# A change to a kernel

A Trainium2 kernel in raw Bass. Each change is traced through the code before it is run; then its result is given, and at the end why.

## The inputs

The reference program's inputs, by name, type and shape:

~~~text
x: float32 [32, 32, 512]
cond_128: float32 [32, 128]
fside_S_0: float32 [32]
L0_cond_weight: float32 [32, 8, 9]
L0_cond_c_weight: float32 [32, 128]
L0_ffn_gate_w: float32 [512, 8]
L0_ffn_up_w: float32 [512, 1024]
L0_ffn_down_w: float32 [1024, 512]
L0_ffn_fc1_w: float32 [512, 256]
L0_ffn_fc2_w: float32 [256, 512]
L0_ffn_expert_w: float32 [256, 256]
L0_ffn_ln_gamma: float32 [512]
L0_ffn_ln_beta: float32 [512]
L1_cond_W0: float32 [128, 128]
L1_cond_b0: float32 [128]
L1_cond_W1: float32 [128, 128]
L1_cond_b1: float32 [128]
L1_cond_W2: float32 [128, 8]
L1_cond_b2: float32 [8]
L1_cond_weight: float32 [8, 32, 32, 1]
L1_cond_bias_k: float32 [8, 32]
L1_ffn_W: float32 [512, 512]
L1_ffn_b: float32 [512]
L1_ffn_Wq: float32 [256, 512]
L1_ffn_Wk: float32 [256, 512]
L1_ffn_A: float32 [8, 16, 512]
L1_ffn_Bm: float32 [8, 512, 16]
~~~

## The kernel

This version passes the check below. Parts that the changes do not touch are left out, as marked.

~~~python
import math
from contextlib import ExitStack
import concourse.bass as bass
from concourse import mybir
F32 = mybir.dt.float32
F32R = mybir.dt.float32r
ALU = mybir.AluOpType
ACT = mybir.ActivationFunctionType
AX_X = mybir.AxisListType.X
P = 128
BANK = 512
def bass_adaln_ffn(
    nc: bass.Bass,
    x: bass.AP,
    cond_128: bass.AP,
    fside_S_0: bass.AP,
    L0_cond_weight: bass.AP,
    L0_cond_c_weight: bass.AP,
    L0_ffn_gate_w: bass.AP,
    L0_ffn_up_w: bass.AP,
    L0_ffn_down_w: bass.AP,
    L0_ffn_fc1_w: bass.AP,
# ... lines 23 to 41 left out
):
    N, C, L = x.shape
    CD = cond_128.shape[1]
    INT = L0_ffn_up_w.shape[1]
    LAT = L0_ffn_fc1_w.shape[1]
    NE = L0_ffn_gate_w.shape[1]
    KT = L0_cond_weight.shape[2]
    CG = L0_cond_weight.shape[1]
    KE, CHID = L1_cond_W2.shape[1], L1_cond_W0.shape[1]
    E, R, _ = L1_ffn_A.shape
    DK = L1_ffn_Wq.shape[0] // E
    EPS = 1e-5
    SPT = P // C
    TILES = N // SPT
    HALVES = 2
    TPH = TILES // HALVES
    NPH = N // HALVES
    TOKH = TPH * P
    PH = L // P
    IC = INT // P
    LC = LAT // P
    G = C // CG
    QW = E * DK
    HH = E * R // 2
    EH = E // 2
    QKW = QW + HH
    NWIN = 3
    XW = P + 2
    NR = 3
    SCALE = 1.0 / math.sqrt(DK)
    assert L == BANK and TOKH == BANK and PH == 4 and C == 32 and KT == 9 and 2 * QKW == 640
    xt_dram = x.rearrange("(t s) c l -> (s c) t l", s=SPT)
    out_dram = out.rearrange("(t s) c l -> (s c) t l", s=SPT)
    ctx_rows = nc.dram_tensor("ctx_rows", [TPH * CG, SPT * G], F32, kind="Internal").ap()
    xph_rows = nc.dram_tensor("xph_rows", [PH, C, SPT, TPH, P], F32, kind="Internal").ap()
    mix_rows = nc.dram_tensor("mix_rows", [N, C], F32, kind="Internal").ap()
    sum_rows = nc.dram_tensor("sum_rows", [HALVES, P, TPH], F32, kind="Internal").ap()
    with ExitStack() as ctx:
        def sb(name, shape, dt=F32, scope=ctx):
            return scope.enter_context(nc.sbuf_tensor(name, shape, dt))
        def sem(name):
            return ctx.enter_context(nc.semaphore(name))
        PS = ctx.enter_context(nc.psum_tensor("PS", [P, 8, BANK], F32))
        D = [PS[:, b, :] for b in range(4)]
        U = [PS[:, 4, :], PS[:, 5, :]]
        M = [PS[:, 6, :], PS[:, 7, :]]
        QK = [(U[0], U[1]), (M[0], M[1])]
# ... lines 89 to 92 left out
        X = sb("X", [P, TILES, L])
        XS = sb("XS", [P, NPH, XW])
# ... lines 95 to 114 left out
        BD = big[:, 1].rearrange("p (t q) -> p t q", q=P)
# ... lines 116 to 128 left out
        qk_raw = sb("qk_raw", [P, PH, 2, QW])
# ... lines 130 to 142 left out
            def se(name, shape):
                return sb(name, shape, F32, early)
# ... lines 145 to 247 left out
        s_AGp = sem("s_AGp")
        s_agg = sem("s_agg")
# ... lines 250 to 257 left out
        s_dn = sem("s_dn")
        s_wgt = sem("s_wgt")
        s_wgh = sem("s_wgh")
        s_wg = sem("s_wg")
# ... lines 262 to 324 left out
        NG = 2 * PH + 2
        def wg_src(g):
            if g < PH:
                return qk_raw[:, g]
            if g < 2 * PH:
                return w_raw[:, g - PH]
            return a_raw.rearrange("p c (a q) -> p c a q", a=2) if g == 2 * PH else b_raw
        def wg_dst(g, hi):
            if g < PH:
                return (qkT_hi if hi else qkT_lo)[:, g, :, 0:QW]
            if g < 2 * PH:
                return (wT_hi if hi else wT_lo)[:, g - PH]
            if g == 2 * PH:
                return (qkT_hi if hi else qkT_lo)[:, :, :, QW:QKW]
            return (bT_hi if hi else bT_lo)[:]
        def wg_turned(g):
            flat = fc_raw[:].rearrange("p a b -> p (a b)") if g < G0 else qk_raw[:].rearrange("p c a q -> p (c a q)")
            n = (fc_raw.shape[1] * fc_raw.shape[2] if g < G0 else PH * L) // L
            v = flat[:, g % n * L:(g % n + 1) * L]
            if g < PH:
                return v.rearrange("p (a q) -> p a q", a=2)
            return v.rearrange("p (c a q) -> p c a q", c=PH, a=2) if g == 2 * PH else v
        def groups_after(h, c):
            if h == 0:
                return {6: [0, 1], 7: [2, 3]}.get(c, [])
            return {4: [G0], 5: [G0 + 1, G0 + 2], 6: [G0 + 3, G0 + 4], 7: [G0 + 5]}.get(c, [])
        def conv_bank(T):
            return ((U[0], U[1], D[2], D[3]), (U[0], U[1], M[0], M[1]))[T // TPH][T % TPH]
        def mix_bank(T):
            return (M[T] if T < 2 else D[T % TPH]).rearrange("p (c t) -> p c t", c=PH)
        def last_half(i):
            return (D[(TILES - 1) % TPH], D[0])[i][:, i * L // 2:(i + 1) * L // 2]
        def bcast_mid(ap, n):
            return ap.unsqueeze(1).broadcast_to([ap.shape[0], n, *ap.shape[1:]])
        def down_done(eng, i):
            h, c = divmod(i, IC)
            if c == IC - 1:
                eng.wait_ge(s_ffn, TPH * (h + 1))
            else:
                eng.wait_ge(s_down, h * (IC - 1) + c + 1)
        XPARTS = [(0, 1), (1, 2), (2, TPH), (TPH, TILES)]
        XV = [10, 10, 10, 10]
        def xs_ready(T, s):
            if T < 3:
                v, a = 3 * T, 2 * T
                return [[(xs_v, v + 1)], [(xs_v, v + 2)], [(xs_v, v + 3), (xs_a, a + 1)], [(xs_a, a + 2)]][s]
            return []
        def phases(t):
            return wide.rearrange("p j (t m) -> p j t m", t=TPH)[:, :, t], \
                X[:, TPH + t, :].rearrange("p (m j) -> p j m", j=PH)
        def of_sample(buf, s):
            return buf.rearrange("m p (t s o) -> m s p t o", t=TPH, s=SPT)[:, s]
        def phase_copy(eng, s, j, t0, t1):
            src = X[C * s:C * (s + 1), t0:t1, :].rearrange("p t (m j) -> p t m j", j=PH)[:, :, :, j]
            a, b = t0 % TPH, (t1 - 1) % TPH + 1
            dst = XS[C * j:C * (j + 1), a * SPT:b * SPT, 1:1 + P]\
                .rearrange("p (t s) m -> p t s m", s=SPT)[:, :, s]
            if eng is nc.vector:
                return nc.vector.tensor_copy(dst, src)
            return nc.scalar.activation(dst, src, ACT.Copy)
        @block.sync
        def _(sp):
            def load_x(i):
                t0, t1 = XPARTS[i]
                sp.dma_start(X[:, t0:t1, :], xt_dram[:, t0:t1, :]).then_inc(ld_x[i], 16)
# ... lines 390 to 430 left out
            def load_blocks(dst, w, sem_):
                wv = w.rearrange("(j c) (p a r) -> a p c j r", c=C, p=PH, r=C)
                for a in range(PH):
                    for p in range(PH):
                        sp.dma_start(dst[C * a:C * (a + 1), p].rearrange("c (j r) -> c j r", r=C), wv[a, p])\
                            .then_inc(sem_, 16)
# ... lines 437 to 475 left out
        def _(pool):
# ... lines 477 to 512 left out
            def split_dn(c):
                pool.wait_ge(s_dnh, c + 1)
                nc.gpsimd.tensor_tensor(dn_lo[:, c, :], dn_raw[:, c, :], dn_hi[:, c, :].bitcast(F32),
                                        ALU.subtract).then_inc(s_dn, 1)
            split_dn(0)
            def add_beta(T):
                if T == 0:
                    pool.wait_ge(ld_gb, 32)
                if T % TPH == 0:
                    pool.wait_ge(xs_v, 9 + T // TPH)
                    pool.wait_ge(xs_a, 6 + T // TPH)
                nc.gpsimd.tensor_tensor(X[:, T, :], X[:, T, :], rowb[:], ALU.add).then_inc(s_xb, 1)
            def norm_scale(T):
                t = T % TPH
                pool.wait_ge(s_mv, T + 1)
                if T >= TPH:
                    pool.wait_ge(s_x1, T - TPH + 1)
                nc.gpsimd.tensor_scalar(ve[:, t:t + 1], mv[:, t, 1:2], EPS, 1.0, ALU.add, ALU.mult)\
                    .then_inc(s_ve, 1)
                pool.wait_ge(s_ve, T + 1)
                nc.gpsimd.tensor_tensor(rstd[:, t:t + 1], ve[:, t:t + 1], nhalf[:], ALU.pow).then_inc(s_rstd, 1)
            def add_bias(h):
                for t in range(TPH):
                    T = h * TPH + t
                    pool.wait_ge(s_yp, T + 1)
                    nc.gpsimd.tensor_tensor(X[:, T, :], X[:, T, :], rowb[:], ALU.add).then_inc(s_x1b, 1)
            def group_split(g):
                pool.wait_ge(s_wgh, g + 1)
                nc.gpsimd.tensor_tensor(wg_dst(g, False), wg_turned(g), wg_dst(g, True).bitcast(F32), ALU.subtract)\
                    .then_inc(s_wg, 1)
            for c in range(1, IC):
                split_dn(c)
                if c == 3:
                    pool.wait_ge(ld_wgrp, 16 * G * PH)
                    nc.gpsimd.tensor_copy(wgrp_op.rearrange("k a (o p) -> k a p o", p=PH),
                                          wgrp.rearrange("k a (p o) -> k a p o", p=PH)).then_inc(s_wgrp, 1)
                if 3 <= c < 3 + TPH:
                    add_beta(c - 3)
                for g in groups_after(0, c):
                    group_split(g)
            for T in range(TPH):
                norm_scale(T)
            pool.wait_ge(s_conv, TILES)
            nc.gpsimd.memset(BD, 0.0).then_inc(s_zero, 1)
            pool.wait_ge(s_zero, 3)
            pool.wait_ge(s_agg, 2)
            for s in range(SPT):
                if s:
                    pool.wait_ge(s_BD, s)
                nc.gpsimd.tensor_copy(BD[C * s:C * (s + 1), :, C * s:C * (s + 1)],
                                      agg.rearrange("p o (t s) -> p s t o", s=SPT)[:, s]).then_inc(s_BD, 1)
            pool.wait_ge(s_BD, SPT)
            for T in range(TPH, TILES):
                add_beta(T)
            for g in range(G0, NG):
                group_split(g)
            for T in range(TPH, TILES):
                norm_scale(T)
            pool.wait_ge(ld_b, 16)
            add_bias(0)
            add_bias(1)
        @block.scalar
        def _(act):
            act.dma_start(wc_nat[:], L0_cond_weight).then_inc(ld_wc, 16)
            act.dma_start(cc_nat[N:N + C], L0_cond_c_weight).then_inc(ld_c, 16)
            act.wait_ge(s_ones, 1)
            nc.scalar.activation(ones_r[:], ones[:], ACT.Copy).then_inc(s_ones, 1)
            def shift_copies(i):
                act.wait_ge(ld_x[i], 16)
                for q in range(XV[i], SPT * PH):
                    s, j = divmod(q, PH)
                    last = phase_copy(nc.scalar, s, j, *XPARTS[i])
                    if i < 3 and q == 11:
                        last.then_inc(xs_a, 1)
                    if i == 0 and q == 11:
                        for a in range(NWIN):
                            act.wait_ge(s_wcT, a + 1)
                            nc.scalar.activation(wconv[:, a], wc_bank[a][:, 0:P], ACT.Copy).then_inc(s_wconv, 1)
                last.then_inc(xs_a, 1)
            def split_up(c):
                act.wait_ge(ld_up[c // (IC // 2)], 16)
                nc.scalar.activation(up_hi[:, c], up_raw[:, :, c * P:(c + 1) * P], ACT.Copy).then_inc(s_uph, 1)
            def split_dn(c):
                act.wait_ge(ld_dn[c // (IC // 2)], 16)
                nc.scalar.activation(dn_hi[:, c, :], dn_raw[:, c, :], ACT.Copy).then_inc(s_dnh, 1)
            def split_H(T):
                t = T % TPH
                hs = slice(t * P, (t + 1) * P)
                if T < TPH:
                    act.wait_ge(s_conv, T + 1)
                    nc.scalar.activation(H_hi[:, :, hs].rearrange("m p (n o) -> m p n o", o=C),
                                         conv_bank(T).rearrange("m (n p o) -> m p n o", n=SPT, p=PH),
                                         ACT.Copy).then_inc(s_Hh, 1)
                    return
                act.wait_ge(s_conv, T + 1)
                nc.scalar.activation(of_sample(H_hi[:], t), conv_bank(T).rearrange("m (t p o) -> m p t o", t=TPH, p=PH),
                                     ACT.Copy).then_inc(s_Hh, 1)
            def up_relu(i):
                act.wait_ge(s_upp, i + 1)
                if i == 0:
                    act.wait_ge(s_rowsp, 1)
                if i:
                    act.wait_ge(s_sq, i)
                nc.scalar.activation(relu[:], U[i % 2], ACT.Relu).then_inc(s_relu, 1)
            def up_split(i):
                act.wait_ge(s_sq, i + 1)
                if i >= NR:
                    down_done(act, i - NR)
                nc.scalar.activation(R_hi[i % NR], U[i % 2], ACT.Copy).then_inc(s_Rh, 1)
            def store_sums(h):
                act.wait_ge(s_sum, h + 1)
                act.dma_start(sum_rows[h], ssum[:]).then_inc(s_sumw, 16)
            def spread_sums(h):
                act.wait_ge(s_sumw, 16 * (h + 1))
                if h:
                    act.wait_ge(s_lats, LC)
                act.dma_start(sbc[:], sum_rows[h].rearrange("p t -> (p t)").partition_broadcast(P)).then_inc(s_sb, 16)
            def gate_copy(h):
                act.wait_ge(s_gT, h + 1)
                if h:
                    act.wait_ge(s_gp, h)
                else:
                    act.wait_ge(s_fc2, 1)
                nc.scalar.activation(glog, M[0][0:2 * NE, :], ACT.Copy).then_inc(s_gTs, 1)
            def lat_split(n):
                act.wait_ge(s_lats, n + 1)
                nc.scalar.activation(lat_hi[:, n % LC], M[(n + 1) % LC], ACT.Copy).then_inc(s_lath, 1)
            def group_split(g):
                act.wait_ge(s_wgt, g + 1)
                nc.scalar.activation(wg_dst(g, True), wg_turned(g), ACT.Copy).then_inc(s_wgh, 1)
            for i in range(3):
                shift_copies(i)
            act.wait_ge(s_exTp, 1)
            nc.scalar.activation(exT_hi.rearrange("p c m -> p (c m)"), D[1], ACT.Copy).then_inc(s_exTh, 1)
            split_up(0)
            split_H(0)
            split_H(1)
            split_H(2)
            split_H(3)
            split_up(1)
            act.wait_ge(ld_gate, 16)
            act.wait_ge(s_gatez, 1)
            nc.scalar.activation(gate_hl[:, :, 0:NE], gate[:], ACT.Copy).then_inc(s_gateh, 1)
            split_up(2)
            for i in range(LC):
                act.wait_ge(s_E2p, i + 1)
                nc.scalar.activation(ex_hi[:, i, :], D[i], ACT.Copy).then_inc(s_E2h, 1)
            act.wait_ge(ld_fc, 16)
            nc.scalar.activation(fc_hi[:], fc_raw[:], ACT.Copy).then_inc(s_fch, 1)
            split_up(3)
            split_up(4)
            def hidden(i):
                act.wait_ge((s_c1p, s_c2p)[i], 1)
                nc.scalar.activation((h1, h2)[i], M[0][:, 0:N], ACT.Gelu, bias=(b0, b1)[i])\
                    .then_inc((s_c1, s_c2)[i], 1)
            def exp_att():
                act.wait_ge(s_att, 3)
                nc.scalar.activation(att[:, 2, :], att[:, 1, :], ACT.Exp, accum_out=att[:, 3, 0:1]).then_inc(s_aexp, 1)
            def split_wk():
                act.wait_ge(ld_wk, 48)
                act.wait_ge(s_down, 3)
                nc.scalar.activation(wk3, wk, ACT.Copy).then_inc(s_wkh, 1)
            def copy_attT():
                act.wait_ge(s_aTp, 1)
                nc.scalar.activation(attT3[:], M[0][0:96, 0:N], ACT.Copy).then_inc(s_aT, 1)
                nc.scalar.activation(attT2[:], M[0][0:KE, 0:N], ACT.Copy).then_inc(s_aT, 1)
            for h in range(HALVES):
                i0 = h * IC
                if h:
                    act.wait_ge(s_grp, 1)
                    act.wait_ge(s_B0, 16)
                    for s in range(SPT):
                        nc.scalar.activation(wide[:, 0, s * P:(s + 1) * P], conv_bank(TPH)[:, s * P:(s + 1) * P],
                                             ACT.Identity, bias=bctx[:, s, 0:1]).then_inc(s_ga, 1)
                    for s in range(SPT):
                        split_H(TPH + s)
                up_relu(i0)
                if h == 0:
                    gate_copy(h)
                    up_split(i0)
                else:
                    up_split(i0)
                    gate_copy(h)
                up_relu(i0 + 1)
                if h == 0:
                    split_dn(0)
                store_sums(h)
                up_split(i0 + 1)
                spread_sums(h)
                if h == 0:
                    act.wait_ge(ld_x[3], 16)
                    nc.scalar.activation(*phases(2), ACT.Copy)
                    nc.scalar.activation(*phases(3), ACT.Copy).then_inc(xs_a, 1)
                    split_up(5)
                up_relu(i0 + 2)
                up_split(i0 + 2)
                for n in range(LC):
                    if h == 0:
                        split_dn(1 + n)
                        split_up(6 + n)
                    lat_split(h * LC + n)
                for c in range(3, IC):
                    if h == 0:
                        if c == 7:
                            copy_attT()
                        split_dn(c)
                        if c == 4:
                            hidden(0)
                    up_relu(i0 + c)
                    up_split(i0 + c)
                    if h == 0 and c == 4:
                        hidden(1)
                        split_wk()
                    if h == 0 and c == 5:
                        exp_att()
                    for g in groups_after(h, c):
                        group_split(g)
            def y_split(T):
                t = T % TPH
                act.wait_ge(s_yb, T + 1)
                nc.scalar.activation(H_hi[:, :, t * P:(t + 1) * P],
                                     mix_bank(T), ACT.Copy).then_inc(s_Yh, 1)
            def q_copy(T):
                act.wait_ge(s_qkp, T + 1)
                if T:
                    act.wait_ge(s_pr, T)
                nc.scalar.activation(qs[:], QK[T % 2][0][:, 0:QW], ACT.Copy).then_inc(s_q, 1)
            def exp_scores(T):
                act.wait_ge(s_nmx, T + 1)
                nc.scalar.activation(sm[:, T % 2, 2, :], sm[:, T % 2, 0, :], ACT.Exp, scale=SCALE,
                                     bias=sm[:, T % 2, 1, 1:2], accum_out=sm[:, T % 2, 3, 0:1]).then_inc(s_e, 1)
            def hw_split(T):
                act.wait_ge(s_hwp, T + 1)
                if T >= 2:
                    act.wait_ge(s_res, T - 1)
                nc.scalar.activation(hwT_hi[:, T % 2], QK[T % 2][0][:, 0:P], ACT.Copy).then_inc(s_hwh, 1)
            y_split(0)
            y_split(1)
            q_copy(0)
            exp_scores(0)
            q_copy(1)
            hw_split(0)
            y_split(2)
            exp_scores(1)
            y_split(3)
            for T in range(1, TILES - 3):
                q_copy(T + 1)
                hw_split(T)
                exp_scores(T + 1)
                y_split(T + 3)
            _, b, c, d = range(TILES - 4, TILES)
            hw_split(b)
            q_copy(c)
            exp_scores(c)
            q_copy(d)
            exp_scores(d)
            hw_split(c)
            hw_split(d)
            act.wait_ge(s_fin, TILES + 1)
            act.dma_start(out_dram[:, d, L // 2:L], X[:, d, L // 2:L]).then_inc(s_out, 16)
        @block.vector
        def _(dve):
            def shift_copies(i):
                dve.wait_ge(ld_x[i], 16)
                for q in range(XV[i]):
                    s, j = divmod(q, PH)
                    last = phase_copy(nc.vector, s, j, *XPARTS[i])
                    if i < 3 and q in (3, 7):
                        last.then_inc(xs_v, 1)
                last.then_inc(xs_v, 1)
            def split_up(c):
                dve.wait_ge(s_uph, c + 1)
                nc.vector.tensor_tensor(up_lo[:, c], up_raw[:, :, c * P:(c + 1) * P], up_hi[:, c].bitcast(F32),
                                        ALU.subtract).then_inc(s_up, 1)
            def split_H(T):
                t = T % TPH
                dve.wait_ge(s_Hh, T + 1)
                hs = slice(t * P, (t + 1) * P)
                if T < TPH:
                    nc.vector.tensor_tensor(H_lo[:, :, hs].rearrange("m p (n o) -> m p n o", o=C),
                                            conv_bank(T).rearrange("m (n p o) -> m p n o", n=SPT, p=PH),
                                            H_hi[:, :, hs].bitcast(F32).rearrange("m p (n o) -> m p n o", o=C),
                                            ALU.subtract).then_inc(s_H, 1)
                    return
                nc.vector.tensor_tensor(of_sample(H_lo[:], t),
                                        conv_bank(T).rearrange("m (t p o) -> m p t o", t=TPH, p=PH),
                                        of_sample(H_hi[:].bitcast(F32), t), ALU.subtract).then_inc(s_H, 1)
            def gate_sum(h):
                dve.wait_ge(s_gp, h + 1)
                parts = M[1][:, 0:TPH * 2 * NE].rearrange("p (t v e) -> p t e v", t=TPH, v=2)
                nc.vector.reduce_sum(logit[:], parts, AX_X).then_inc(s_logit, 1)
                dve.wait_ge(s_logit, h + 1)
                for t in range(TPH):
                    last = nc.vector.max(top[:, t], logit[:, t])
                last.then_inc(s_top, 1)
                dve.wait_ge(s_top, h + 1)
                if h:
                    dve.wait_ge(s_sumw, 16 * h)
                nc.vector.tensor_tensor(ssum[:].unsqueeze(2), top[:, :, 0:1], top[:, :, 1:2], ALU.add)\
                    .then_inc(s_sum, 1)
            def up_square(i):
                dve.wait_ge(s_relu, i + 1)
                nc.vector.tensor_tensor(U[i % 2], U[i % 2], relu[:], ALU.mult).then_inc(s_sq, 1)
            def up_split(i):
                dve.wait_ge(s_Rh, i + 1)
                nc.vector.tensor_tensor(R_lo[i % NR], U[i % 2], R_hi[i % NR].bitcast(F32),
                                        ALU.subtract).then_inc(s_R, 1)
            def lat_scale(n):
                dve.wait_ge(s_latp, n + 1)
                dve.wait_ge(s_sb, 16 * (n // LC + 1))
                b = M[(n + 1) % LC].rearrange("m (t q) -> m t q", t=TPH)
                nc.vector.tensor_tensor(b, b, sbc[:].rearrange("m (q t) -> m t q", t=TPH), ALU.mult).then_inc(s_lats, 1)
            def lat_split(n):
                dve.wait_ge(s_lath, n + 1)
                nc.vector.tensor_tensor(lat_lo[:, n % LC], M[(n + 1) % LC], lat_hi[:, n % LC].bitcast(F32),
                                        ALU.subtract).then_inc(s_lat, 1)
            def turn_group(g):
                if g == 0:
                    dve.wait_ge(ld_qk, 16 * 2 * PH * PH)
                    dve.wait_ge(s_fc, 1)
                    dve.wait_ge(s_dn, IC // 2)
                elif g == G0:
                    dve.wait_ge(ld_w, 16 * PH * PH)
                    dve.wait_ge(s_BD, SPT)
                    dve.wait_ge(s_dn, IC)
                elif g == 2 * PH:
                    dve.wait_ge(ld_ab, 16 * (PH * PH + E))
                if 2 <= g < G0:
                    dve.wait_ge(s_wg, g - 1)
                elif g >= 2 * G0:
                    dve.wait_ge(s_wg, g - G0 + 1)
                nc.vector.transpose(wg_turned(g), wg_src(g)).then_inc(s_wgt, 1)
            def norm_stats(T):
                dve.wait_ge(s_ffn, T + 1)
                nc.vector.bn_stats(st6[:, T % 2], D[T % TPH]).then_inc(s_bn, 1)
                dve.wait_ge(s_bn, T + 1)
                if T >= TPH:
                    dve.wait_ge(s_ve, T - TPH + 1)
                nc.vector.bn_aggr(mv[:, T % TPH], st6[:, T % 2]).then_inc(s_mv, 1)
                dve.wait_ge(s_mv, T + 1)
                if T == 0:
                    dve.wait_ge(ld_gb, 32)
                nc.vector.scalar_tensor_tensor(D[T % TPH], D[T % TPH], mv[:, T % TPH, 0:1], gamma[:],
                                               ALU.subtract, ALU.mult).then_inc(s_cen, 1)
            def norm_apply(T):
                dve.wait_ge(s_rstd, T + 1)
                dve.wait_ge(s_cen, T + 1)
                dve.wait_ge(s_xb, T + 1)
                nc.vector.scalar_tensor_tensor(X[:, T, :], D[T % TPH], rstd[:, T % TPH:T % TPH + 1], X[:, T, :],
                                               ALU.mult, ALU.add).then_inc(s_x1, 1)
            nc.vector.memset(ones[:], 1.0).then_inc(s_ones, 1)
            dve.wait_ge(ld_wc, 16)
            dve.wait_ge(s_zero, 1)
            dve.wait_ge(s_gmask, 3)
            nc.vector.tensor_tensor(
                wc_pad[0:C, PH - 1:PH - 1 + KT, :].rearrange("p k (g i) -> p k g i", g=G),
                wc_nat[:].rearrange("p i k -> p k i").unsqueeze(2).broadcast_to([C, KT, G, CG]),
                gmask[:].unsqueeze(1).unsqueeze(3).broadcast_to([C, KT, G, CG]), ALU.mult).then_inc(s_wcp, 1)
            for i in range(3):
                shift_copies(i)
            dve.wait_ge(s_cTp, 1)
            nc.vector.tensor_copy(cT[:], bcast_mid(M[0][:, 0:N], 4))
            nc.vector.tensor_copy(cwT[:], M[0][:, N:N + C]).then_inc(s_cT, 1)
            dve.wait_ge(ld_fc2, 16)
            nc.vector.tensor_copy(fc2_hi, fc2[:]).then_inc(s_fc2h, 1)
            dve.wait_ge(s_fc2h, 1)
            nc.vector.tensor_tensor(fc2_lo, fc2[:], fc2_hi.bitcast(F32), ALU.subtract).then_inc(s_fc2, 1)
            dve.wait_ge(ld_fs, 16)
            dve.wait_ge(s_ctxp, 1)
            nc.vector.tensor_tensor(rows[:], M[0][0:2 * N, 64:64 + C], fsb[:], ALU.add).then_inc(s_ctx, 1)
            dve.wait_ge(s_ctx, 1)
            nc.vector.tensor_copy(rows_hl[:], rows[:]).then_inc(s_ctx, 1)
            dve.wait_ge(s_ctx, 2)
            nc.vector.tensor_tensor(rows_hl[N:2 * N], rows[N:2 * N], rows_hl[N:2 * N].bitcast(F32),
                                    ALU.subtract).then_inc(s_ctx, 1)
            dve.wait_ge(s_ctx, 3)
            dve.wait_ge(s_turn2, 3)
            nc.vector.tensor_tensor(fold, bcast_mid(rows_hl[:].bitcast(F32), N // 2),
                                    turn2[:, 0:N // 2].unsqueeze(2).broadcast_to([2 * N, N // 2, C]), ALU.mult)\
                .then_inc(s_rows, 1)
            dve.wait_ge(s_exTh, 1)
            nc.vector.tensor_tensor(exT_lo.rearrange("p c m -> p (c m)"), D[1],
                                    exT_hi.rearrange("p c m -> p (c m)").bitcast(F32), ALU.subtract).then_inc(s_exT, 1)
            split_up(0)
            split_H(0)
            split_H(1)
            split_H(2)
            split_H(3)
            split_up(1)
            dve.wait_ge(s_gateh, 1)
            nc.vector.tensor_tensor(gate_hl[:, :, NE:2 * NE], gate[:], gate_hl[:, :, 0:NE].bitcast(F32),
                                    ALU.subtract).then_inc(s_gate, 1)
            split_up(2)
            def split_E2():
                dve.wait_ge(s_E2p, LC)
                for i in range(LC):
                    dve.wait_ge(s_E2h, i + 1)
                    nc.vector.tensor_tensor(ex_lo[:, i, :], D[i], ex_hi[:, i, :].bitcast(F32),
                                            ALU.subtract).then_inc(s_E2, 1)
            def att_scores():
                dve.wait_ge(s_lgp, 1)
                nc.vector.tensor_tensor(att[:, 0, :], M[0][0:N, 0:KE], b2, ALU.add).then_inc(s_att, 1)
                dve.wait_ge(s_att, 1)
                nc.vector.reduce_max(att[:, 3, 1:2], att[:, 0, :], AX_X).then_inc(s_att, 1)
                dve.wait_ge(s_att, 2)
                nc.vector.tensor_scalar(att[:, 1, :], att[:, 0, :], att[:, 3, 1:2], None, ALU.subtract)\
                    .then_inc(s_att, 1)
            def att_weights():
                dve.wait_ge(s_aexp, 1)
                nc.vector.reciprocal(att[:, 3, 2:3], att[:, 3, 0:1]).then_inc(s_att, 1)
                dve.wait_ge(s_att, 4)
                dve.wait_ge(s_att3, 1)
                nc.vector.tensor_scalar(att3[:, :, 0:KE], bcast_mid(att[:, 2, :], 3), att[:, 3, 2:3], None, ALU.mult)\
                    .then_inc(s_att, 1)
            def split_wk():
                dve.wait_ge(s_wkh, 1)
                nc.vector.tensor_tensor(wk3[32:64], wk[32:64], wk3[32:64].bitcast(F32), ALU.subtract).then_inc(s_wk, 1)
            def split_attT():
                dve.wait_ge(s_aT, 1)
                nc.vector.tensor_tensor(attT3[64:96], M[0][64:96, 0:N], attT3[64:96].bitcast(F32),
                                        ALU.subtract).then_inc(s_aTl, 1)
            def copy_aggb():
                dve.wait_ge(s_aggbp, 1)
                nc.vector.tensor_copy(aggb[:], M[0][N:2 * N, 0:C]).then_inc(s_aggb, 1)
            def turn_agg():
                dve.wait_ge(s_AGp, 1)
                for b in range(2):
                    nc.vector.transpose(agg[:, b * (C // 2):(b + 1) * (C // 2), :].rearrange("i o n -> i (o n)"),
                                        M[b][0:C, :]).then_inc(s_agg, 1)
            for h in range(HALVES):
                i0 = h * IC
                if h:
                    dve.wait_ge(s_grp, 1)
                    dve.wait_ge(s_B0, 16)
                    for g in range(1, G):
                        nc.vector.tensor_tensor(wide[:, g].rearrange("q (s m) -> q s m", s=SPT),
                                                conv_bank(TPH + g).rearrange("q (s m) -> q s m", s=SPT),
                                                bctx[:, :, g].unsqueeze(2).broadcast_to([P, SPT, P]), ALU.add)\
                            .then_inc(s_gv, 1)
                    for T in range(TPH, TILES):
                        split_H(T)
                    norm_stats(0)
                    norm_stats(1)
                    norm_apply(0)
                up_square(i0)
                if h:
                    norm_stats(2)
                up_split(i0)
                if h:
                    norm_apply(1)
                else:
                    gate_sum(h)
                up_square(i0 + 1)
                if h:
                    gate_sum(h)
                    norm_stats(3)
                if h == 0:
                    split_E2()
                up_split(i0 + 1)
                if h:
                    norm_apply(2)
                    norm_apply(3)
                if h == 0:
                    split_up(3)
                    dve.wait_ge(ld_x[3], 16)
                    nc.vector.tensor_copy(*phases(0))
                    nc.vector.tensor_copy(*phases(1)).then_inc(xs_v, 1)
                up_square(i0 + 2)
                up_split(i0 + 2)
                for n in range(LC):
                    if h == 0:
                        split_up(4 + n)
                    lat_scale(h * LC + n)
                    lat_split(h * LC + n)
                for c in range(3, IC):
                    if h == 0 and c == 7:
                        split_attT()
                        copy_aggb()
                        turn_agg()
                    up_square(i0 + c)
                    up_split(i0 + c)
                    if h == 0 and c in (3, 4):
                        split_up(3 + c)
                    if h == 0 and c == 4:
                        split_wk()
                    if h == 0 and c == 5:
                        att_scores()
                        att_weights()
                    for g in groups_after(h, c):
                        turn_group(g)
            def y_bias(T):
                dve.wait_ge(s_yp, T + 1)
                if T == 0:
                    dve.wait_ge(s_B1, 16)
                b = mix_bank(T)
                nc.vector.tensor_tensor(b, b, bcast_mid(B1[:, T * P:(T + 1) * P], PH), ALU.add).then_inc(s_yb, 1)
            def y_split(T):
                hs = slice(T % TPH * P, (T % TPH + 1) * P)
                dve.wait_ge(s_Yh, T + 1)
                nc.vector.tensor_tensor(H_lo[:, :, hs], mix_bank(T), H_hi[:, :, hs].bitcast(F32),
                                        ALU.subtract).then_inc(s_Y, 1)
            def scores(T):
                s = sm[:, T % 2]
                dve.wait_ge(s_q, T + 1)
                nc.vector.tensor_tensor(pr[:], QK[T % 2][1][:, 0:QW], qs[:], ALU.mult).then_inc(s_pr, 1)
                dve.wait_ge(s_pr, T + 1)
                nc.vector.reduce_sum(s[:, 0, :], pr[:].rearrange("p (e d) -> p e d", e=E), AX_X).then_inc(s_sc, 1)
                dve.wait_ge(s_sc, T + 1)
                nc.vector.reduce_max(s[:, 1, 0:1], s[:, 0, :], AX_X).then_inc(s_mx, 1)
                dve.wait_ge(s_mx, T + 1)
                nc.vector.tensor_scalar(s[:, 1, 1:2], s[:, 1, 0:1], -SCALE, None, ALU.mult).then_inc(s_nmx, 1)
            def weigh(T):
                s = sm[:, T % 2]
                dve.wait_ge(s_e, T + 1)
                nc.vector.reciprocal(s[:, 3, 1:2], s[:, 3, 0:1]).then_inc(s_rc, 1)
                dve.wait_ge(s_rc, T + 1)
                if T:
                    dve.wait_ge(s_hwp, T)
                for a in range(2):
                    last = nc.vector.scalar_tensor_tensor(
                        hw[:, a * HH:(a + 1) * HH].rearrange("p (e r) -> p e r", e=EH),
                        QK[T % 2][a][:, QW:QKW].rearrange("p (e r) -> p e r", e=EH), s[:, 3, 1:2],
                        s[:, 2, a * EH:(a + 1) * EH].unsqueeze(2).broadcast_to([P, EH, R]), ALU.mult, ALU.mult)
                last.then_inc(s_hw, 1)
            def hw_split(T):
                dve.wait_ge(s_hwh, T + 1)
                nc.vector.tensor_tensor(hwT_lo[:, T % 2], QK[T % 2][0][:, 0:P], hwT_hi[:, T % 2].bitcast(F32),
                                        ALU.subtract).then_inc(s_hwT, 1)
            def finish(T):
                dve.wait_ge(s_res, T + 1)
                dve.wait_ge(s_x1b, T + 1)
                nc.vector.tensor_tensor(X[:, T, :], D[T % TPH], X[:, T, :], ALU.add).then_inc(s_fin, 1)
            def finish_halves(T):
                dve.wait_ge(s_x1b, T + 1)
                for i in range(2):
                    dve.wait_ge(s_res, T + 1 + i)
                    ls = slice(i * L // 2, (i + 1) * L // 2)
                    nc.vector.tensor_tensor(X[:, T, ls], last_half(i), X[:, T, ls], ALU.add).then_inc(s_fin, 1)
            y_bias(0)
            y_split(0)
            y_bias(1)
            norm_stats(TPH)
            y_split(1)
            norm_stats(TPH + 1)
            norm_apply(TPH)
            norm_stats(TPH + 2)
            norm_apply(TPH + 1)
            norm_stats(TPH + 3)
            norm_apply(TPH + 2)
            scores(0)
            norm_apply(TPH + 3)
            weigh(0)
            scores(1)
            hw_split(0)
            y_bias(2)
            weigh(1)
            y_split(2)
            y_bias(3)
            y_split(3)
            finish(0)
            for T in range(1, TILES - 3):
                scores(T + 1)
                hw_split(T)
                weigh(T + 1)
                y_bias(T + 3)
                y_split(T + 3)
                if T < TILES - 4:
                    finish(T)
            a, b, c, d = range(TILES - 4, TILES)
            hw_split(b)
            finish(a)
            scores(c)
            weigh(c)
            scores(d)
            hw_split(c)
            weigh(d)
            finish(b)
            finish(c)
            hw_split(d)
            finish_halves(d)
        @block.tensor
        def _(pe):
            def mm3(o, lh, ll, rh, rl, start, stop):
                nc.tensor.matmul(o, lh, rh, start=start, stop=False)
                nc.tensor.matmul(o, lh, rl, start=False, stop=False)
                return nc.tensor.matmul(o, ll, rh, start=False, stop=stop)
            def conv(T, samples=range(SPT)):
                for s in samples:
                    for sem_, n in xs_ready(T, s):
                        pe.wait_ge(sem_, n)
                    for a in range(NWIN):
                        if T == 0 and s == 0:
                            pe.wait_ge(s_wconv, a + 1)
                        last = nc.tensor.matmul(conv_bank(T)[:, s * P:(s + 1) * P],
                                                XS[:, T % TPH * SPT + s, a:a + P], wconv[:, a],
                                                start=(a == 0 and s == 0), stop=False)
            def group_convs():
                pe.wait_ge(s_wgrp, 1)
                pe.wait_ge(ld_xs, 16 * G * PH)
                pe.wait_ge(s_R, IC)
                pe.wait_ge(s_lat, LC)
                pe.wait_ge(s_agg, 2)
                pe.wait_ge(s_aggb, 1)
                for a in range(NWIN):
                    for t in range(TPH):
                        for g in range(G):
                            gs = slice(C * g, C * (g + 1))
                            last = nc.tensor.matmul(conv_bank(TPH + g)[C * t:C * (t + 1), :],
                                                    wgrp_op[gs, a],
                                                    XS[gs, :, a:a + P].rearrange("k (s t) m -> k t s m", t=TPH)[:, t],
                                                    start=(a == 0), stop=(a == NWIN - 1))
                last.then_inc(s_grp, 1)
            def turn_groups():
                pe.wait_ge(s_ga, SPT)
                pe.wait_ge(s_gv, G - 1)
                for s in range(SPT):
                    view = conv_bank(TPH + s).rearrange("m (t p g o) -> m g t o p", p=PH, g=G, o=CG)
                    for g in range(G):
                        last = nc.tensor.transpose(view[:, g], wide[:, g, s * P:(s + 1) * P], ident[:])
                    last.then_inc(s_conv, 1)
            def conv_bias(T):
                if T == 0:
                    pe.wait_ge(s_ones, 2)
                    pe.wait_ge(s_rows, 1)
                    pe.wait_ge(s_foldz, 2)
                nc.tensor.matmul(conv_bank(T).rearrange("m (n p o) -> m n p o", n=SPT, p=PH), ones_r[:],
                                 fold128[:, T * SPT:(T + 1) * SPT, :].unsqueeze(2).broadcast_to([P, SPT, PH, C]),
                                 start=False, stop=True).then_inc(s_conv, 1)
            def gate_rows(h):
                if h == 0:
                    pe.wait_ge(s_gate, 1)
                for p in range(PH):
                    nc.tensor.matmul(M[0], gate_hl[:, p], H_hi[:, p], start=(p == 0), stop=False)
                    last = nc.tensor.matmul(M[0], gate_hl[:, p], H_lo[:, p], start=False, stop=(p == PH - 1))
                last.then_inc(s_gT, 1)
            def gate_logits(h):
                pe.wait_ge(s_gTs, h + 1)
                for t in range(TPH):
                    last = nc.tensor.transpose(M[1][:, t * 2 * NE:(t + 1) * 2 * NE],
                                               glog[:, t * P:(t + 1) * P], ident[0:2 * NE, 0:2 * NE])
                last.then_inc(s_gp, 1)
            def up(i):
                h, c = divmod(i, IC)
                if h == 0:
                    pe.wait_ge(s_up, c + 1)
                if c < 2:
                    pe.wait_ge(s_H, TPH * (h + 1))
                if i >= 2:
                    pe.wait_ge(s_R, i - 1)
                for p in range(PH):
                    last = mm3(U[i % 2], up_hi[:, c, p], up_lo[:, c, p], H_hi[:, p], H_lo[:, p],
                               p == 0, p == PH - 1)
                last.then_inc(s_upp, 1)
            def latent(n):
                h, c = divmod(n, LC)
                if c == 0:
                    pe.wait_ge(s_logit, h + 1)
                else:
                    pe.wait_ge(s_gTs, h + 1)
                if h == 0:
                    pe.wait_ge(s_fc, 1)
                for p in range(PH):
                    last = mm3(M[(n + 1) % LC], fc_hi[:, p, c * P:(c + 1) * P], fc_lo[:, p, c * P:(c + 1) * P],
                               H_hi[:, p], H_lo[:, p], p == 0, p == PH - 1)
                last.then_inc(s_latp, 1)
            def down(i):
                h, c = divmod(i, IC)
                pe.wait_ge(s_R, i + 1)
                if h == 0:
                    pe.wait_ge(s_dn, c + 1)
                for t in range(TPH):
                    if h and c == 0:
                        pe.wait_ge(s_x1, t + 1)
                    if h == 0 and c == 0:
                        pe.wait_ge(s_E2, LC)
                    ts = slice(t * P, (t + 1) * P)
                    last = mm3(D[t], R_hi[i % NR][:, ts], R_lo[i % NR][:, ts], dn_hi[:, c], dn_lo[:, c],
                               c == 0, c == IC - 1)
                    if c == IC - 1:
                        last.then_inc(s_ffn, 1)
                    elif t == TPH - 1:
                        last.then_inc(s_down, 1)
            def routed(h):
                pe.wait_ge(s_lat, LC * (h + 1))
                for t in range(TPH):
                    ts = slice(t * P, (t + 1) * P)
                    for c in range(LC):
                        mm3(D[t], lat_hi[:, c, ts], lat_lo[:, c, ts], ex_hi[:, c], ex_lo[:, c], False, False)
# ... lines 1201 to 1214 left out
            def qk(T):
                ts = slice(T % TPH * P, (T % TPH + 1) * P)
                pe.wait_ge(s_Y, T + 1)
                if T == 0:
                    pe.wait_ge(s_wg, NG)
                if T >= 2:
                    pe.wait_ge(s_hwT, T - 1)
                for a in range(2):
                    for p in range(PH):
                        last = mm3(QK[T % 2][a][:, 0:QKW], H_hi[:, p, ts], H_lo[:, p, ts],
                                   qkT_hi[:, p, a], qkT_lo[:, p, a], p == 0, p == PH - 1)
                last.then_inc(s_qkp, 1)
            def dense(T, parts=range(PH)):
                ts = slice(T % TPH * P, (T % TPH + 1) * P)
                if T < 2:
                    pe.wait_ge(s_x1, TPH + T + 1)
                for p in parts:
                    mm3(D[T % TPH], H_hi[:, p, ts], H_lo[:, p, ts], wT_hi[:, p], wT_lo[:, p], p == 0, False)
            def turn_hw(T):
                pe.wait_ge(s_hw, T + 1)
                nc.tensor.transpose(QK[T % 2][0][:, 0:P], hw[:], ident[:]).then_inc(s_hwp, 1)
            def combine(T):
                pe.wait_ge(s_hwT, T + 1)
                mm3(D[T % TPH], hwT_hi[:, T % 2], hwT_lo[:, T % 2], bT_hi[:], bT_lo[:], False, True)\
                    .then_inc(s_res, 1)
            def dense_half(T, i):
                ts = slice(T % TPH * P, (T % TPH + 1) * P)
                ls = slice(i * L // 2, (i + 1) * L // 2)
                if i:
                    pe.wait_ge(s_fin, TILES - TPH + 1)
                for p in range(PH):
                    mm3(last_half(i), H_hi[:, p, ts], H_lo[:, p, ts], wT_hi[:, p, ls], wT_lo[:, p, ls], p == 0, False)
            def combine_half(T, i):
                ls = slice(i * L // 2, (i + 1) * L // 2)
                pe.wait_ge(s_hwT, T + 1)
                mm3(last_half(i), hwT_hi[:, T % 2], hwT_lo[:, T % 2], bT_hi[:, ls], bT_lo[:, ls], False, True)\
                    .then_inc(s_res, 1)
            def turn_expert():
                pe.wait_ge(ld_ex, 16)
                for mc in range(LC):
                    for lc in range(LC):
                        last = nc.tensor.transpose(D[1][:, mc * LAT + lc * P:mc * LAT + (lc + 1) * P],
                                                   exraw[:, lc, mc * P:(mc + 1) * P], ident[:])
                last.then_inc(s_exTp, 1)
            def warm(n, w=P):
                for _ in range(n):
                    nc.tensor.matmul(D[0][:, 0:w], ones[:], ones[:, 0:w], start=True, stop=True)
# ... lines 1262 to 1295 left out
            def turn_att():
                pe.wait_ge(s_att, 5)
                nc.tensor.transpose(M[0][0:96, 0:N], att3[:].rearrange("n b k -> n (b k)"), ident[0:N, 0:N])\
                    .then_inc(s_aTp, 1)
            def mixing():
                pe.wait_ge(s_aT, 2)
                pe.wait_ge(s_aTl, 1)
                nc.tensor.matmul(M[0][N:2 * N, 0:C], attT2[:], bk[:], start=True, stop=True).then_inc(s_aggbp, 1)
                pe.wait_ge(s_wk, 1)
                wf = wk3.rearrange("k o i -> k (o i)")
                for b in range(2):
                    last = nc.tensor.matmul(M[b][0:N, :], attT3[:], wf[:, b * BANK:(b + 1) * BANK],
                                            start=True, stop=True)
                last.then_inc(s_AGp, 1)
            def cond_layer0():
                pe.wait_ge(ld_cond, 16 * 7)
                nc.tensor.matmul(M[0][:, 0:N], W0, cT[:, 0], start=True, stop=True).then_inc(s_c1p, 1)
            def cond_layer1():
                pe.wait_ge(s_c1, 1)
                nc.tensor.matmul(M[0][:, 0:N], W1, h1, start=True, stop=True).then_inc(s_c2p, 1)
            def cond_logits():
                pe.wait_ge(s_c2, 1)
                nc.tensor.matmul(M[0][0:N, 0:KE], h2, W2, start=True, stop=True).then_inc(s_lgp, 1)
            for h in range(HALVES):
# ... lines 1320 to 1331 left out
                for c in range(IC if h else IC - 2):
                    down(h * IC + c)
                    if c == 1:
                        routed(h)
                    if h == 0 and c == 1:
                        cond_layer0()
                    if h == 0 and c == 2:
                        cond_layer1()
                    if h == 0 and c == 4:
                        mixing()
                    if c + 3 < IC:
                        up(h * IC + c + 3)
                    if h == 0 and c == 2:
                        cond_logits()
                    if h == 0 and c == 3:
                        turn_att()
                    if h and IC - 3 <= c < IC - 1:
                        mix(c - IC + 3)
            qk(0)
# ... lines 1351 to 1379 left out
_INS = ['x', 'cond_128', 'fside_S_0', 'L0_cond_weight', 'L0_cond_c_weight', 'L0_ffn_gate_w', 'L0_ffn_up_w',
# ... lines 1381 to 1383 left out
_OUTS = [((32, 32, 512), 'float32')]
def kernel(**inputs):
# ... lines 1386 to 1391 left out
    for name in _INS:
        a = _np.ascontiguousarray(inputs[name])
        arrays[f"in_{name}_dram"] = a
        args.append(nc.dram_tensor(f"in_{name}_dram", a.shape, _mybir.dt.from_np(a.dtype), kind="ExternalInput").ap())
    for i, (shape, dtype) in enumerate(_OUTS):
        dt = _mybir.dt.from_np(_np.dtype(dtype))
        args.append(nc.dram_tensor(f"out_{i}_dram", shape, dt, kind="ExternalOutput").ap())
# ... lines 1399 to 1403 left out
~~~

## The check

Each version is built for the chip and then run in the instruction-level simulator with its race detector on. The run must end, and the outputs must be finite and agree with the reference within bounds. A version can fail by a data race, a semaphore race, a deadlock, NaN or inf, wrong values, a read of memory that it has not written, or a refusal by the build. The simulator fills memory that was never written with NaN and refuses most reads of bytes that still belong to an earlier tile.

## Change 1, to the kernel above

~~~diff
--- before.py
+++ after.py
@@ -713,8 +713,6 @@
                     lat_split(h * LC + n)
                 for c in range(3, IC):
                     if h == 0:
-                        if c == 7:
-                            copy_attT()
                         split_dn(c)
                         if c == 4:
                             hidden(0)
@@ -725,6 +723,8 @@
                         split_wk()
                     if h == 0 and c == 5:
                         exp_att()
+                    if h == 0 and c == 6:
+                        copy_attT()
                     for g in groups_after(h, c):
                         group_split(g)
             def y_split(T):
@@ -935,6 +935,7 @@
                 dve.wait_ge(s_aggbp, 1)
                 nc.vector.tensor_copy(aggb[:], M[0][N:2 * N, 0:C]).then_inc(s_aggb, 1)
             def turn_agg():
+                dve.wait_ge(s_wgt, 2)
                 dve.wait_ge(s_AGp, 1)
                 for b in range(2):
                     nc.vector.transpose(agg[:, b * (C // 2):(b + 1) * (C // 2), :].rearrange("i o n -> i (o n)"),
@@ -986,7 +987,6 @@
                     lat_split(h * LC + n)
                 for c in range(3, IC):
                     if h == 0 and c == 7:
-                        split_attT()
                         copy_aggb()
                         turn_agg()
                     up_square(i0 + c)
@@ -998,6 +998,8 @@
                     if h == 0 and c == 5:
                         att_scores()
                         att_weights()
+                    if h == 0 and c == 6:
+                        split_attT()
                     for g in groups_after(h, c):
                         turn_group(g)
             def y_bias(T):
~~~

### Trace

1. Hunks in order.
 - ACT: `copy_attT()` leaves the head of c == 7 in half 0.
 - ACT: it now stands in c == 6, after `up_split` and before group_split(0) and (1). It reads M[0] (PSUM bank 6), writes attT3 and attT2, and uses s_aTp and s_aT.
 - DVE: `turn_agg` gains `dve.wait_ge(s_wgt, 2)` ahead of its s_AGp wait.
 - DVE: `split_attT()` leaves the head of c == 7.
 - DVE: it now stands in c == 6, before turn_group(0) and (1). It uses M[0][64:96], attT3[64:96], s_aT and s_aTl.

2. Can ACT block in c == 6? `copy_attT` waits s_aTp >= 1. PE raises it in turn_att, issued at c == 3 after down(3) and up(6). up(6) waits s_R >= 5, the DVE up_split(4). turn_att waits s_att >= 5, given by DVE att_weights at c == 5, which uses ACT exp_att from its own c == 5. None of this depends on ACT after up_split(6), so the wait is met.

3. Can DVE block in c == 6? split_attT waits s_aT >= 1, raised by the first ACT copy. ACT reaches it after up_split(6), which needs s_sq >= 7 from DVE up_square(6), already issued, and down_done(3), s_down >= 4. PE has issued down(3) before turn_att. The group_split calls that wait s_wgt now stand behind the copies, so no circle through s_wgt forms.

4. PE next. down(4) waits s_R >= 5, then mixing waits s_aT >= 2, s_aTl >= 1 and s_wk >= 1. split_wk is at c == 4 on both engines, with s_down >= 3 satisfied by down(2). mixing then raises s_aggbp and s_AGp. up(7) follows with s_R >= 6. At c == 7 DVE takes copy_aggb, turn_agg and up_square(7); ACT takes split_dn(7) and up_relu(7). PE needs neither before up(7), so no cycle appears.

5. Can the new `s_wgt >= 2` hang? The increments come from turn_group(0) and (1), issued by DVE itself at c == 6 under `{6: [0, 1], 7: [2, 3]}`. They need ld_qk, s_fc and s_dn >= 4. Pool gives the fourth s_dn at c == 3 from ACT split_dn(3), long before. Each increment is one, on one queue, and the third comes only after turn_agg, so the value 2 has one meaning.

6. What did the old position order implicitly? Formerly DVE waited s_aT at c == 7, and ACT raised it after group_split(1), which waits s_wgt >= 2. DVE therefore knew that both transposes had completed before turn_agg wrote agg. agg holds C*N*4 = 4 KiB per partition, and qk_raw[:, 0:2] is 2*512*4 = 4 KiB. turn_group(G0), whose output goes to qk_raw, waits `s_BD, SPT`, which suggests that agg may share qk_raw. The declaration of agg is left out. If it is shared, the hazard is turn_agg writing while turn_group(0/1) still reads. The Trainium skill (VectorE page) says the DRAIN is no data fence, so a semaphore is needed; `dve.wait_ge(s_wgt, 2)` supplies exactly that.

7. Does DVE also lose knowledge that ACT group_split(0/1) finished? Those read fc_raw and write qkT_hi. turn_group(2) rewrites fc_raw slot 2 % 2 = 0 after s_wg >= 1, and Pool raises that after s_wgh >= 1. turn_group(3) waits s_wg >= 2. turn_agg itself touches M[0], M[1] and agg, and agg cannot sit in fc_raw, since groups 2 and 3 overwrite it before Pool reads agg. So the lost edge guards nothing visible.

8. PSUM banks. ACT reads M[0][0:96], then M[0][0:KE], while DVE may read M[0][64:96] during the second. The three bands of att3 make 96 rows, so KE fits in 32 and the second read stays in quadrant 0; the Trainium skill (PSUM page) lets different quadrants proceed together. PE rewrites M[0] only after both s_aT counts and s_aTl. M[1] was last read by lat_split(0), covered by routed's s_lat >= 2. During c == 6 PE works on D or waits.

9. SBUF accesses of the moved pieces. attT3[64:96] is written by DVE after the first ACT copy completes. mixing reads after s_aTl. No earlier reader of attT3 or attT2 is printed, and `attT3[:]` reads like an own tensor. copy_aggb now comes before the s_wgt wait; it writes `aggb[:]`, with its declaration left out, after s_aggbp. Operands and engines are unchanged.

10. Weighing. No circular wait and no unordered access shows in the printed lines. The riskiest access is turn_agg's write of agg against the sources of turn_group(0/1), closed by `dve.wait_ge(s_wgt, 2)`. What remains is aliasing in unprinted declarations. The forecast is a pass.

Verdict before the run: it passes the check (chance of passing: 88 in 100).

### Result

The version passed the check.

## Why change 1 passed

A near version failed with a data race:

~~~text
RaceCondition: Single-core race (core 0)
WRITE(qk_raw) without proper synchronization with prior op READ(qk_raw) which is DVE instruction #90, but this WRITE is only synchronized with DVE instructions through #89.
Prior Instruction I-866 : DVE StreamTranspose wait:S[s_dn]>=4 out=[dt.float32@fc_raw_set:[[1024, 128], [1, 512]]] in=[dt.float32@qk_raw_set:[[2048, 128], [1, 512]]]  update:S[s_wgt]++1
Current Instruction I-871 : DVE StreamTranspose wait:S[s_AGp]>=1 out=[dt.float32@qk_raw_set:[[2048, 32], [1, 512]]] in=[dt.float32@PS_set+3072:[[4096, 32], [1, 512]]]  update:S[s_agg]++1
~~~

From that version to this one:

~~~diff
--- before.py
+++ after.py
@@ -936,4 +936,5 @@
                 nc.vector.tensor_copy(aggb[:], M[0][N:2 * N, 0:C]).then_inc(s_aggb, 1)
             def turn_agg():
+                dve.wait_ge(s_wgt, 2)
                 dve.wait_ge(s_AGp, 1)
                 for b in range(2):
~~~

The easiest place to break was `turn_agg`. The message shows its PSUM source at `PS_set+3072`, bank 6, which is M[0]. Its output is the first 512 elements of `qk_raw_set` on 32 partitions. `turn_group(0)`, DVE instruction #90 (I-866), reads those same elements.

In the passing kernel `copy_attT()` stood at c == 7, after ACT's `group_split(1)` with its `act.wait_ge(s_wgt, g + 1)`, that is 2. DVE's wait on `s_aT` in `split_attT` therefore proved that both transposes had finished.

With both pieces moved ahead of the groups, `s_AGp` leads back to `s_aT`, `s_aTl` and `s_wk`, none of whose increments waits for `turn_group(0)`. The message's "only synchronized with DVE instructions through #89" fits this, #89 being likely `split_attT`.

The added `dve.wait_ge(s_wgt, 2)` restores the proof for groups 0 and 1. The second half of agg against `turn_group(1)` is likely the same hazard, though the message names only the first pair. The wait cannot hang, because DVE issues both increments at c == 6 and the third only after `turn_agg`.

The deciding rule comes from the message: a DVE write over bytes that an earlier DVE instruction reads needs a proven completion. The VectorE page measures only read-after-write without a semaphore. How the near version behaves on a chip was not run.

The trace in hindsight. The forecast was right. Step 6 decided it: it recovered the old chain through `group_split(1)` and suspected that agg shares `qk_raw[:, 0:2]`. The declaration of agg is left out, so that was inference; the message now confirms the overlap for the first 512 elements.

Step 8 is false in "During c == 6 PE works on D or waits". Once `copy_attT()` and `split_attT()` of c == 6 have raised `s_aT` and `s_aTl`, PE can run `mixing()`, writing M[0] and M[1], and then `up(7)`, writing U[1], while DVE is still in the groups of c == 6. The step's own waits on `s_aT` and `s_aTl` still protect M[0].

Step 9 guessed that `attT3` "reads like an own tensor", and `aggb` was equally unprinted. The simulator reported no conflict on either. It settles nothing about the chip.

To carry over. When a cross-engine handshake is moved ahead of other work on both engines, list which earlier completions its wait used to prove, and check that any later write over buffers read by that work still comes after a wait or an explicit drain covering every such read.
